# A change to a kernel

A Trainium2 kernel in Tile for eight cores. Each change is traced through the code before it is run; then its result is given, and at the end why.

## The inputs

From the reference program:

~~~python
kernel_name = 'mk_adj_resnorm_d4_adj_r2_b4bfcc'
~~~

The reference program's inputs, by name, type and shape, before any split over the cores:

~~~text
x: bfloat16 [128, 128, 128]
adj: bfloat16 [128, 128]
L0_gnn_Wg0: bfloat16 [128, 128]
L0_gnn_bg0: bfloat16 [128]
L0_gnn_Wg1: bfloat16 [128, 128]
L0_gnn_bg1: bfloat16 [128]
L0_gnn_Wih: bfloat16 [4, 512, 128]
L0_gnn_Whh: bfloat16 [4, 512, 128]
L0_gnn_bih: bfloat16 [4, 512]
L0_gnn_bhh: bfloat16 [4, 512]
L1_gnn_W: bfloat16 [128, 384]
L2_gnn_W1: bfloat16 [256, 128]
L2_gnn_b1: bfloat16 [256]
L2_gnn_g1: bfloat16 [256]
L2_gnn_be1: bfloat16 [256]
L2_gnn_W2: bfloat16 [128, 256]
L2_gnn_b2: bfloat16 [128]
L2_gnn_g2: bfloat16 [128]
L2_gnn_be2: bfloat16 [128]
L3_gnn_W: bfloat16 [3, 128, 128]
L3_gnn_bias: bfloat16 [128]
~~~

## The kernel

This version passes the check below. Lines that stand in the diff are not repeated here, as marked.

~~~python
from concourse import mybir, bass
from concourse.kernels.custom_comms.mesh import tile_mesh_allgather_device
bf = mybir.dt.bfloat16
f32 = mybir.dt.float32
A = mybir.ActivationFunctionType
O = mybir.AluOpType
X = mybir.AxisListType.X
GROUPS = [list(range(8))]
EPS = 1e-5
NEG = -1e30
def input_shard_spec():
    return {"x": (("core_a", "core_b", "hbm"), None, None)}
def kernel(tc, ins, outs):
    nc = tc.nc
    ins = {k: v[tuple(slice(None) for _ in v.shape)] for k, v in ins.items()}
    V, S, G, T = nc.vector, nc.scalar, nc.gpsimd, nc.tensor
    with (
# ... lines 18 to 56 stand in the diff
        nc.sync.dma_start(out=w1[:], in_=ins["L2_gnn_W1"].rearrange("(a c) d -> c a d", c=128))
        w2 = cp.tile([128, 256], bf, name="w2")
        nc.sync.dma_start(out=w2[:], in_=ins["L2_gnn_W2"])
        w3 = cp.tile([128, 3, 128], bf, name="w3")
        nc.sync.dma_start(out=w3[:], in_=ins["L3_gnn_W"].rearrange("k f o -> f k o"))
        bnp = cp.tile([6, 128], bf, name="bnp")
        nc.sync.dma_start(out=bnp[0:2, :], in_=ins["L2_gnn_g1"].rearrange("(a c) -> a c", c=128))
        nc.sync.dma_start(out=bnp[2:4, :], in_=ins["L2_gnn_be1"].rearrange("(a c) -> a c", c=128))
        nc.sync.dma_start(out=bnp[4:5, :], in_=ins["L2_gnn_g2"].unsqueeze(0))
        nc.sync.dma_start(out=bnp[5:6, :], in_=ins["L2_gnn_be2"].unsqueeze(0))
        b3 = cp.tile([1, 128], bf, name="b3")
# ... lines 68 to 114 stand in the diff
                V.tensor_scalar(dst, p3[:], 0.0, None, O.max)
# ... lines 116 to 205 stand in the diff
            for b in range(4):
                V.bn_stats(st[:, b, :], src4[:, b, :])
# ... lines 208 to 274 stand in the diff
                        o0 = (bb * 4 + h) * 33
                        T.matmul(po[:, o0 : o0 + 33], pT[h][:, b * 128 : (b + 1) * 128], va[:, b, h, :], start=(bb == 0 and h == 0), stop=(bb == 1 and h == 3))
                pov = po[:, 0:264].rearrange("p (a c) -> p a c", c=33)
                rc = wp.tile([128, 8], f32, name="rc")
# ... lines 279 to 285 stand in the diff
                    O.add,
# ... lines 287 to 333 stand in the diff
        V.memset(ones1[:], 1.0)
        an = cp.tile([128, 128], f32, name="an")
        anT = cp.tile([128, 128], f32, name="anT")
        V.tensor_tensor(an[:], adj[:], ident[:], O.add)
        V.tensor_tensor(anT[:], adjT[:], ident[:], O.add)
        ad = cp.tile([128, 128], f32, name="ad")
        V.tensor_tensor(ad[:], adj[:], ident[:], O.mult)
        dg = cp.tile([128, 4], f32, name="dg")
        V.reduce_sum(dg[:, 0:1], an[:], axis=X)
        V.reduce_sum(dg[:, 1:2], anT[:], axis=X)
        V.reduce_sum(dg[:, 2:3], ad[:], axis=X)
        deg = cp.tile([128, 1], f32, name="deg")
        V.tensor_tensor(deg[:], dg[:, 0:1], dg[:, 1:2], O.add)
        deg2 = cp.tile([128, 1], f32, name="deg2")
        V.tensor_tensor(deg2[:], deg[:], dg[:, 2:3], O.subtract)
        V.tensor_scalar(deg2[:], deg2[:], -1.0, None, O.add)
        dinv = cp.tile([128, 1], f32, name="dinv")
# ... lines 351 to 363 stand in the diff
        T.transpose(pw[:, 384:512], w2[:, 128:256], ident[:])
# ... lines 365 to 371 stand in the diff
        V.tensor_tensor(a3[:, 0, :], adjT[:], ident[:], O.mult)
        G.affine_select(out=a3[:, 1, :], in_=adjT[:], compare_op=O.is_gt, fill=0.0, base=0, pattern=[[-1, 128]], channel_multiplier=1)
# ... lines 374 to 391 stand in the diff
                V.bn_aggr(mv[:, k, :], stats[:, k, :, :].rearrange("p a b -> p (a b)"))
            snd = cp.tile([128, nh, 2], f32, name="snd" + tag)
            V.tensor_copy(snd[:, :, 0], mv[:, :, 0])
            V.tensor_tensor(snd[:, :, 1], mv[:, :, 0], mv[:, :, 0], O.mult)
            V.tensor_tensor(snd[:, :, 1], snd[:, :, 1], mv[:, :, 1], O.add)
            rcv = cp.tile([128, 8, nh * 2], f32, name="rcv" + tag)
            tile_mesh_allgather_device(
                tc, rcv[:], snd[:].rearrange("p a b -> p (a b)"), "R p f -> S p R f", replica_groups=GROUPS
            )
            sm = cp.tile([128, nh, 2], f32, name="sm" + tag)
            V.tensor_reduce(sm[:].rearrange("p a b -> p (a b)"), rcv[:].rearrange("p r f -> p f r"), X, O.add)
            V.tensor_scalar(sm[:], sm[:], 0.125, None, O.mult)
            ve = cp.tile([128, nh], f32, name="bve" + tag)
            V.tensor_tensor(ve[:], sm[:, :, 0], sm[:, :, 0], O.mult)
            V.tensor_tensor(ve[:], sm[:, :, 1], ve[:], O.subtract)
            V.tensor_scalar(ve[:], ve[:], 0.0, EPS, O.max, O.add)
            rs = cp.tile([128, nh], f32, name="brs" + tag)
            G.tensor_tensor(rs[:], ve[:], nhalf[:, 0:nh], O.pow)
            return mv, sm, rs
        mv1, sm1, rs1 = combine(st1, 2, "1")
        sc1 = cp.tile([128, 2], f32, name="sc1")
        V.tensor_tensor(sc1[:], rs1[:], bnc[:, 0:2], O.mult)
        bi1 = cp.tile([128, 2], f32, name="bi1")
        V.tensor_tensor(bi1[:], sm1[:, :, 0], sc1[:], O.mult)
        V.tensor_tensor(bi1[:], bnc[:, 2:4], bi1[:], O.subtract)
        nb1 = cp.tile([128, 2], f32, name="nb1")
        V.tensor_scalar(nb1[:], bi1[:], -1.0, None, O.mult)
        st2 = cp.tile([128, 1, 4, 6], f32, name="st2")
        oT = cp.tile([128, 16, 128], bf, name="oT")
        pos = []
        for q in range(4):
            hb = []
            for hf in range(2):
                pz = misc()
                T.matmul(pz[:], w1T[:, hf * 128 : (hf + 1) * 128], aT[:, 4 * q : 4 * q + 4, :].rearrange("p a b -> p (a b)"), start=True, stop=True)
                hq = wp.tile([128, 512], bf, name="hq", tag=f"hq{hf}")
                if hf == 0:
                    S.activation(hq[:], pz[:], A.Relu, bias=bi1[:, 0:1], scale=sc1[:, 0:1])
                else:
                    V.tensor_scalar(hq[:], pz[:], sc1[:, 1:2], nb1[:, 1:2], O.mult, O.max)
                hb.append(hq)
            po = misc()
            pos.append(po[:])
            for hf in range(2):
                T.matmul(pos[q], w2T[:, hf, :], hb[hf][:], start=(hf == 0), stop=(hf == 1))
            V.bn_stats(st2[:, 0, q, :], pos[q])
        mv2, sm2, rs2 = combine(st2, 1, "2")
        nlm = cp.tile([128, 1], f32, name="nlm")
        V.tensor_scalar(nlm[:], mv2[:, 0, 0:1], -1.0, None, O.mult)
        for q in range(4):
            S.activation(oT[:, 4 * q : 4 * q + 4, :].rearrange("p a b -> p (a b)"), pos[q], A.Identity, bias=nlm[:])
        sc2 = cp.tile([128, 1], f32, name="sc2")
        V.tensor_tensor(sc2[:], rs2[:], bnc[:, 4:5], O.mult)
        bi2 = cp.tile([128, 1], f32, name="bi2")
        V.tensor_tensor(bi2[:], sm2[:, :, 0], mv2[:, 0, 0:1], O.subtract)
        V.tensor_tensor(bi2[:], bi2[:], sc2[:], O.mult)
        V.tensor_tensor(bi2[:], bnc[:, 5:6], bi2[:], O.subtract)
        d2 = cp.tile([128, 128], bf, name="d2")
        V.tensor_scalar(d2[:], cen[:], sc2[:], None, O.mult)
        b2 = cp.tile([128, 128], bf, name="b2")
        V.tensor_copy(b2[:], bi2[:].to_broadcast([128, 128]))
        outb = cp.tile([128, 16, 128], bf, name="outb")
        every = cp.tile([128, 4, 8, 512], bf, name="every")
        for q in range(4):
            qs = slice(4 * q, 4 * q + 4)
            py = misc()
            T.matmul(py[:], ident[:], x2[:, qs, :].rearrange("p a b -> p (a b)"), start=True, stop=False)
            T.matmul(py[:], b2[:], cen4[:].rearrange("p a b -> p (a b)"), start=False, stop=False)
            for b in range(4):
                T.matmul(py[:, b * 128 : (b + 1) * 128], oT[:, 4 * q + b, :], d2[:], start=False, stop=(b == 3))
            py4 = py[:].rearrange("p (a b) -> p a b", b=128)
            mv, rstd = ln_stats(py4, "3")
            x3 = wp.tile([128, 4, 128], bf, name="x3")
            V.tensor_tensor(x3[:], py4, rstd[:].unsqueeze(2).to_broadcast([128, 4, 128]), O.mult)
            yk = wp.tile([128, 4, 3, 128], bf, name="yk")
            for bp in range(2):
                for bb in range(2):
                    pk = misc()
                    T.matmul(pk[:, 0:384], x3[:, bp * 2 + bb, :], a3[:].rearrange("p a b -> p (a b)"), start=True, stop=True)
                    eng = S.copy if bb == 0 else V.tensor_copy
                    eng(yk[:, 2 * bp + bb, :, :].rearrange("p k i -> p (k i)"), pk[:, 0:384])
            po = misc()
            T.matmul(po[:], ident[:], x3[:].rearrange("p a b -> p (a b)"), start=True, stop=False)
            T.matmul(po[:], ones1[:], b34[:].rearrange("p a b -> p (a b)"), start=False, stop=False)
            for b in range(4):
                for k in range(3):
                    T.matmul(po[:, b * 128 : (b + 1) * 128], yk[:, b, k, :], w3[:, k, :], start=False, stop=(b == 3 and k == 2))
            po4 = po[:].rearrange("p (a b) -> p a b", b=128)
            mv, rstd = ln_stats(po4, "4")
            nms = wp.tile([128, 4], f32, name="nms")
            V.tensor_tensor(nms[:], mv[:, :, 0], rstd[:], O.mult)
            V.tensor_scalar(nms[:], nms[:], -1.0, None, O.mult)
            for b in range(4):
                if b % 2 == 0:
                    S.activation(outb[:, 4 * q + b, :], po4[:, b, :], A.Identity, bias=nms[:, b : b + 1], scale=rstd[:, b : b + 1])
                else:
                    V.tensor_scalar(outb[:, 4 * q + b, :], po4[:, b, :], mv[:, b, 0:1], rstd[:, b : b + 1], O.subtract, O.mult)
            tile_mesh_allgather_device(
                tc, every[:, q, :, :], outb[:, qs, :].rearrange("p a b -> p (a b)"), "R p f -> S p R f", replica_groups=GROUPS
            )
            for r in range(8):
                (nc.sync, nc.scalar)[r % 2].dma_start(
                    out=outs[0][r * 16 + 4 * q : r * 16 + 4 * q + 4, :, :].rearrange("b t d -> t b d"),
                    in_=every[:, q, r, :].rearrange("p (a b) -> p a b", b=128),
                )
~~~

## The check

Each version is built for the chip and then run in the instruction-level simulator with its race detector on. The run must end, and the outputs must be finite and agree with the reference within bounds. A version can fail by a data race, a semaphore race, a deadlock, NaN or inf, wrong values, a read of memory that it has not written, or a refusal by the build. The simulator fills memory that was never written with NaN and refuses most reads of bytes that still belong to an earlier tile. Tile gives a tile its slot at its first write; tiles of one tag take their slots in the order in which the code first writes them, while other ready work may be reordered; a deadlock over slots is found when the kernel is built.

## Change 1, to the kernel above

~~~diff
--- before.py
+++ after.py
@@ -18,39 +18,48 @@
         tc.sbuf_pool(name="const", bufs=1) as cp,
         tc.sbuf_pool(name="work", bufs=2) as wp,
         tc.sbuf_pool(name="lp", bufs=1) as lp,
-        tc.sbuf_pool(name="w4", bufs=4) as w4,
-        tc.psum_pool(name="pm", bufs=8) as pm,
+        tc.psum_pool(name="pg", bufs=4) as pgp,
+        tc.psum_pool(name="pl", bufs=1) as plp,
     ):
+        def pgt(dt=f32, n=512):
+            return pgp.tile([128, n], dt, name="pg", tag="pg")
+        def plt(k, dt=f32, n=512):
+            return plp.tile([128, n], dt, name=f"pl{k}", tag=f"pl{k}")
+        turn = [0]
+        def pla(dt=f32, n=512):
+            turn[0] += 1
+            return plt(turn[0] % 4, dt, n)
         def misc(dt=f32, n=512):
-            return pm.tile([128, n], dt, name="misc", tag="misc")
+            turn[0] += 1
+            return pgt(dt, n) if turn[0] % 2 else plt(turn[0] // 2 % 4, dt, n)
         adj = cp.tile([128, 128], bf, name="adj")
         nc.sync.dma_start(out=adj[:], in_=ins["adj"])
         x = cp.tile([128, 16, 128], bf, name="x")
-        def load_x(q):
-            nc.sync.dma_start(
+        def load_x(eng, q):
+            eng.dma_start(
                 out=x[:, 4 * q : 4 * q + 4, :], in_=ins["x"][4 * q : 4 * q + 4].rearrange("b t d -> t b d")
             )
-        load_x(0)
+        load_x(nc.sync, 0)
         wg = cp.tile([128, 2, 128], bf, name="wg")
         bg = cp.tile([1, 2, 128], bf, name="bg")
         nc.scalar.dma_start(out=wg[:, 0, :], in_=ins["L0_gnn_Wg0"])
         nc.scalar.dma_start(out=bg[:, 0, :], in_=ins["L0_gnn_bg0"].unsqueeze(0))
-        nc.scalar.dma_start(out=bg[:, 1, :], in_=ins["L0_gnn_bg1"].unsqueeze(0))
-        nc.scalar.dma_start(out=wg[:, 1, :], in_=ins["L0_gnn_Wg1"])
         wih_d = ins["L0_gnn_Wih"].rearrange("p r h -> (p r) h")
         whh_d = ins["L0_gnn_Whh"].rearrange("p r h -> (p r) h")
+        nc.scalar.dma_start(out=wg[:, 1, :], in_=ins["L0_gnn_Wg1"])
+        nc.scalar.dma_start(out=bg[:, 1, :], in_=ins["L0_gnn_bg1"].unsqueeze(0))
         wi1 = cp.tile([128, 4, 128], bf, name="wi1")
-        nc.scalar.dma_start(out=wi1[:], in_=wih_d[0:512, :].rearrange("(g u) h -> u g h", u=128))
-        bl = cp.tile([16, 2, 128], bf, name="bl")
-        nc.scalar.dma_start(out=bl[:, 0, :], in_=ins["L0_gnn_bih"].rearrange("p (g u) -> (p g) u", u=128))
-        nc.scalar.dma_start(out=bl[:, 1, :], in_=ins["L0_gnn_bhh"].rearrange("p (g u) -> (p g) u", u=128))
-        load_x(1)
+        nc.sync.dma_start(out=wi1[:], in_=wih_d[0:512, :].rearrange("(u k) h -> u k h", k=4))
+        bl = cp.tile([8, 4, 128], bf, name="bl")
+        nc.scalar.dma_start(out=bl[0:4, :, :], in_=ins["L0_gnn_bih"].rearrange("p (g u) -> g p u", u=128))
+        nc.scalar.dma_start(out=bl[4:8, :, :], in_=ins["L0_gnn_bhh"].rearrange("p (g u) -> g p u", u=128))
+        load_x(nc.sync, 1)
         wih = cp.tile([128, 12, 128], bf, name="wih")
         whh = cp.tile([128, 12, 128], bf, name="whh")
-        load_x(2)
         nc.sync.dma_start(out=wih[:], in_=wih_d[512:2048, :].rearrange("(u k) h -> u k h", k=12))
-        load_x(3)
+        load_x(nc.sync, 2)
         nc.sync.dma_start(out=whh[:], in_=whh_d[512:2048, :].rearrange("(u k) h -> u k h", k=12))
+        load_x(nc.sync, 3)
         wqkv = cp.tile([128, 384], bf, name="wqkv")
         nc.sync.dma_start(out=wqkv[:], in_=ins["L1_gnn_W"])
         w1 = cp.tile([128, 2, 128], bf, name="w1")
@@ -68,47 +77,50 @@
         nc.sync.dma_start(out=b3[:], in_=ins["L3_gnn_bias"].unsqueeze(0))
         S.preload_act_table(A.Exp)
         ident = cp.tile([128, 128], bf, name="ident")
-        V.memset(ident[:], 0.0)
+        G.memset(ident[:], 0.0)
         G.affine_select(out=ident[:], in_=ident[:], compare_op=O.not_equal, fill=1.0, base=0, pattern=[[-1, 128]], channel_multiplier=1)
         onec = cp.tile([128, 1], bf, name="onec")
         V.memset(onec[:], 1.0)
         nhalf = cp.tile([128, 16], f32, name="nhalf")
         V.memset(nhalf[:], -0.5)
+        ind = cp.tile([8, 4, 512], bf, name="ind")
+        V.memset(ind[:], 0.0)
+        for base in (1, 5, -3):
+            G.affine_select(out=ind[:], in_=ind[:], compare_op=O.not_equal, fill=1.0, base=base, pattern=[[1, 4], [0, 512]], channel_multiplier=-1)
+        SLOT = {1: 0, 2: 1, 3: 2, 0: 3}
+        GATE = [1, 2, 3, 0]
         adjT = cp.tile([128, 128], bf, name="adjT")
-        pt = misc(bf, 1024)
+        pt = pgt(bf, 1024)
         T.transpose(pt[:, 0:128], adj[:], ident[:])
         V.tensor_copy(adjT[:], pt[:, 0:128])
         rs4 = cp.tile([1, 4, 128], bf, name="rs4")
-        pr = misc()
+        pr = pgt()
         T.matmul(pr[0:1, 0:128], onec[:], adjT[:], start=True, stop=True)
         V.tensor_copy(rs4[:], pr[0:1, 0:128].unsqueeze(1).to_broadcast([1, 4, 128]))
         bg4 = cp.tile([1, 4, 128], bf, name="bg4")
         V.tensor_copy(bg4[:], bg[:, 0, :].unsqueeze(1).to_broadcast([1, 4, 128]))
-        hT = [cp.tile([128, 8, 128], bf, name=f"hT{k}") for k in range(2)]
+        hT = [cp.tile([128, 4, 128], bf, name=f"hT{k}") for k in range(4)]
         def gcn(q):
-            p0 = misc()
+            p0 = pgt()
             for b in range(4):
                 T.matmul(p0[:, b * 128 : (b + 1) * 128], x[:, 4 * q + b, :], adjT[:], start=(b == 0), stop=(b == 3))
             a0 = wp.tile([128, 512], bf, name="a0")
             V.tensor_copy(a0[:], p0[:])
-            p1 = misc()
+            p1 = pgt()
             T.matmul(p1[:], rs4[:, 0, :], bg4[:].rearrange("p a b -> p (a b)"), start=True, stop=False)
             for b in range(4):
                 T.matmul(p1[:, b * 128 : (b + 1) * 128], a0[:, b * 128 : (b + 1) * 128], wg[:, 0, :], start=False, stop=(b == 3))
             h1 = wp.tile([128, 512], bf, name="h1")
-            if q < 2:
-                S.activation(h1[:], p1[:], A.Relu)
-            else:
-                V.tensor_scalar(h1[:], p1[:], 0.0, None, O.max)
-            p2 = misc()
+            S.activation(h1[:], p1[:], A.Relu)
+            p2 = pgt()
             for b in range(4):
                 T.matmul(p2[:, b * 128 : (b + 1) * 128], h1[:, b * 128 : (b + 1) * 128], adjT[:], start=(b == 0), stop=(b == 3))
             a1 = wp.tile([128, 512], bf, name="a1")
             V.tensor_copy(a1[:], p2[:])
-            p3 = misc()
+            p3 = pgt()
             T.matmul(p3[:], bg[:, 1, :], rs4[:].rearrange("p a b -> p (a b)"), start=True, stop=False)
             T.matmul(p3[:], wg[:, 1, :], a1[:], start=False, stop=True)
-            dst = hT[q // 2][:, 4 * (q % 2) : 4 * (q % 2) + 4, :].rearrange("p a b -> p (a b)")
+            dst = hT[q][:].rearrange("p a b -> p (a b)")
             if q < 2:
                 S.activation(dst, p3[:], A.Relu)
             else:
@@ -116,90 +128,100 @@
         wi1T = cp.tile([128, 4, 128], bf, name="wi1T")
         wihT = cp.tile([128, 12, 128], bf, name="wihT")
         whhT = cp.tile([128, 12, 128], bf, name="whhT")
-        bias = cp.tile([128, 16], f32, name="bias")
         def prep1():
-            p = misc(bf, 1024)
-            for g in range(4):
-                T.transpose(p[:, g * 128 : (g + 1) * 128], wi1[:, g, :], ident[:])
-            S.copy(wi1T[:].rearrange("p a b -> p (a b)"), p[:, 0:512])
-            pb = misc()
-            T.matmul(pb[:, 0:16], bl[:, 0, :], ident[0:16, 0:16], start=True, stop=False)
-            T.matmul(pb[:, 0:16], bl[:, 1, :], ident[0:16, 0:16], start=False, stop=True)
-            for g in range(4):
-                V.tensor_scalar(bias[:, g::4], pb[:, g:16:4], 1.0 if g == 2 else 0.5, None, O.mult)
+            V.tensor_scalar(blg[:], bl[:], gsc[:], None, O.mult)
+            p = pgt(bf, 1024)
+            for k in range(4):
+                T.transpose(p[:, k * 128 : (k + 1) * 128], wi1[:, k, :], ident[:])
+            S.copy(wi1T[:].rearrange("p a b -> p (a b)").rearrange("p (u k) -> p k u", k=4), p[:, 0:512].rearrange("p (a b) -> p a b", b=128))
+            V.tensor_scalar(wi1T[:, 2, :], wi1T[:, 2, :], 2.0, None, O.mult)
+        blg = cp.tile([8, 4, 128], bf, name="blg")
+        gsc = cp.tile([8, 1], f32, name="gsc")
+        V.memset(gsc[:], 1.0)
+        for base in (-2, -6):
+            G.affine_select(out=gsc[:], in_=gsc[:], compare_op=O.not_equal, fill=2.0, base=base, pattern=[[0, 1]], channel_multiplier=1)
         def prep2():
             for dst, src in ((wihT, wih), (whhT, whh)):
                 dv = dst[:].rearrange("p a b -> p (a b)").rearrange("p (u k) -> p k u", k=12)
                 for k0 in (0, 8):
                     n = min(8, 12 - k0)
-                    p = misc(bf, 1024)
+                    p = pgt(bf, 1024)
                     for j in range(n):
                         T.transpose(p[:, j * 128 : (j + 1) * 128], src[:, k0 + j, :], ident[:])
                     S.copy(dv[:, k0 : k0 + n, :], p[:, : n * 128].rearrange("p (a b) -> p a b", b=128))
-        def act_gate(out, ps, g, p):
-            S.activation(out, ps, A.Tanh, bias=bias[:, (p - 1) * 4 + g : (p - 1) * 4 + g + 1], scale=1.0 if g == 2 else 0.5)
-        def half_plus(eng, t):
-            eng.tensor_scalar(t, t, 0.5, 0.5, O.mult, O.add)
+                V.tensor_scalar(dst[:, 2::4, :], dst[:, 2::4, :], 2.0, None, O.mult)
         def ltile(n, name):
-            pool = wp if name[0:2] in ("c_", "hs") else lp
-            return pool.tile([128, n], bf, name=name, tag=name)
-        def lstm1(q):
-            hh = hT[q // 2][:, 4 * (q % 2) : 4 * (q % 2) + 4, :].rearrange("p a b -> p (a b)")
-            sfx = f"_{q % 2 + 2 * (q // 2)}"
-            gt = {}
-            for g in (0, 2, 3):
-                ps = misc()
-                T.matmul(ps[:], wi1T[:, g, :], hh, start=True, stop=True)
-                gt[g] = ltile(512, f"p{g}" + sfx)
-                act_gate(gt[g][:], ps[:], g, 1)
-            half_plus(V, gt[0][:])
-            half_plus(G, gt[3][:])
-            c = ltile(512, "pc" + sfx)
-            V.tensor_tensor(c[:], gt[0][:], gt[2][:], O.mult)
-            tcn = ltile(512, "pt" + sfx)
-            S.activation(tcn[:], c[:], A.Tanh)
-            V.tensor_tensor(hh, gt[3][:], tcn[:], O.mult)
-        def lstm(hf):
-            for p in range(2, 5):
-                nw = 128 // p
-                n = 8 * nw
-                cc = hs = None
-                for s in range(p):
-                    xin = hT[hf][:, :, s : s + p * (nw - 1) + 1 : p]
-                    order = [0, 2] + ([1] if s else []) + [3]
-                    gt = ltile(4 * 512, f"g_{hf}")
-                    slot = {0: 0, 1: 1, 3: 2, 2: 3}
-                    gv = {g: gt[:, slot[g] * n : slot[g] * n + n] for g in range(4)}
-                    ps = None
-                    per = 512 // n
-                    for j, g in enumerate(order):
-                        if j % per == 0:
-                            ps = misc()
-                        o = ps[:, (j % per) * n : (j % per) * n + n]
-                        kk = (p - 2) * 4 + g
-                        T.matmul(o.rearrange("p (a b) -> p a b", b=nw), wihT[:, kk, :], xin, start=(j % per == 0), stop=(s == 0), skip_group_check=True)
-                        if s:
-                            T.matmul(o, whhT[:, kk, :], hs[:, :n], start=False, stop=True, skip_group_check=True)
-                        act_gate(gv[g], o, g, p)
-                    half_plus(V, gt[:, 0 : (2 * n if s else n)])
-                    half_plus(G, gv[3])
-                    c = ltile(512, f"c_{hf}")
-                    if s == 0:
-                        V.tensor_tensor(c[:, :n], gv[0], gv[2], O.mult)
-                    else:
-                        ig = ltile(512, f"ig_{hf}")
-                        V.tensor_tensor(ig[:, :n], gv[0], gv[2], O.mult)
-                        fc = ltile(512, f"fc_{hf}")
-                        V.tensor_tensor(fc[:, :n], gv[1], cc[:, :n], O.mult)
-                        V.tensor_tensor(c[:, :n], fc[:, :n], ig[:, :n], O.add)
-                    cc = c
-                    tcn = ltile(512, f"tc_{hf}")
-                    S.activation(tcn[:, :n], c[:, :n], A.Tanh)
-                    if s < p - 1:
-                        hs = ltile(512, f"hs_{hf}")
-                        V.tensor_tensor(hs[:, :n], gv[3], tcn[:, :n], O.mult)
-                    else:
-                        V.tensor_tensor(xin, gv[3].rearrange("p (a b) -> p a b", b=nw), tcn[:, :n].rearrange("p (a b) -> p a b", b=nw), O.mult)
+            return lp.tile([128, n], bf, name=name, tag=name)
+        def gates(q, p, s, xin, hs, n, gt, ps, slots):
+            k0, m = slots[0], len(slots)
+            lo = ps[:, : m * n]
+            shape = lambda a: a.rearrange("p (a b) -> p a b", b=n // 4)
+            T.matmul(lo.rearrange("p (m n) -> p m n", n=n), blg[:, p - 1, :], ind[:, k0 : k0 + m, :n], start=True, stop=False, skip_group_check=True)
+            for j, sl in enumerate(slots):
+                o = ps[:, j * n : j * n + n]
+                kk = (p - 2) * 4 + GATE[sl]
+                w = wi1T[:, GATE[sl], :] if p == 1 else wihT[:, kk, :]
+                T.matmul(shape(o), w, xin, start=False, stop=(s == 0), skip_group_check=True)
+            if s:
+                for j, sl in enumerate(slots):
+                    T.matmul(ps[:, j * n : j * n + n], whhT[:, (p - 2) * 4 + GATE[sl], :], hs, start=False, stop=True, skip_group_check=True)
+            S.activation(gt[:, k0 * n : (k0 + m) * n], lo, A.Tanh, scale=0.5)
+        def lstm(q, p):
+            nw = 128 // p
+            n = 4 * nw
+            C = hs = None
+            for s in range(p):
+                xin = hT[q][:, :, s : s + p * (nw - 1) + 1 : p]
+                gt = ltile(2048, f"gt{q}")
+                order = list(range(0 if s else 1, 4))
+                per = 512 // n
+                for j in range(0, len(order), per):
+                    gates(q, p, s, xin, hs, n, gt, plt(q) if j == 0 else pgt(), order[j : j + per])
+                gv = [gt[:, k * n : k * n + n] for k in range(4)]
+                G.tensor_scalar(gv[2], gv[2], 0.5, 0.5, O.mult, O.add)
+                Cn = wp.tile([128, 512], bf, name=f"C{q}", tag=f"C{q}")[:, :n]
+                if s == 0:
+                    V.scalar_tensor_tensor(Cn, gv[3], 1.0, gv[1], O.add, O.mult)
+                else:
+                    u = ltile(256, f"u{q}")[:, :n]
+                    w = ltile(256, f"w{q}")[:, :n]
+                    V.scalar_tensor_tensor(u, gv[0], 1.0, C, O.add, O.mult)
+                    V.scalar_tensor_tensor(w, gv[3], 1.0, gv[1], O.add, O.mult)
+                    V.scalar_tensor_tensor(Cn, u, 0.5, w, O.mult, O.add)
+                C = Cn
+                tcn = ltile(512, f"tc{q}")[:, :n]
+                S.activation(tcn, C, A.Tanh, scale=0.5)
+                if s < p - 1:
+                    hs = wp.tile([128, 256], bf, name=f"hs{q}", tag=f"hs{q}")[:, :n]
+                    V.tensor_tensor(hs, gv[2], tcn, O.mult)
+                else:
+                    V.tensor_tensor(xin, gv[2].rearrange("p (a b) -> p a b", b=nw), tcn.rearrange("p (a b) -> p a b", b=nw), O.mult)
+        cen = cp.tile([128, 128], bf, name="cen")
+        xm = cp.tile([128, 16], f32, name="xm")
+        xc = cp.tile([128, 16, 128], bf, name="xc")
+        mask4 = cp.tile([128, 4, 128], bf, name="mask4")
+        maskT4 = cp.tile([128, 4, 128], bf, name="maskT4")
+        sel = cp.tile([128, 4, 128], bf, name="sel")
+        nm = [cp.tile([128, 128], bf, name=f"nm{k}") for k in range(2)]
+        vaug = [cp.tile([128, 4, 4, 33], bf, name=f"vaug{k}") for k in range(4)]
+        def prep_attn():
+            V.tensor_scalar(cen[:], ident[:], -1.0 / 128, None, O.add)
+            for m, a, nme in ((mask4, adj, "mk0"), (maskT4, adjT, "mk1")):
+                mk = cp.tile([128, 128], bf, name=nme)
+                V.tensor_scalar(mk[:], a[:], 0.0, NEG, O.is_equal, O.mult)
+                V.tensor_copy(m[:], mk[:].unsqueeze(1).to_broadcast([128, 4, 128]))
+            G.memset(sel[:], 0.0)
+            for h in range(4):
+                G.affine_select(out=sel[:], in_=sel[:], compare_op=O.not_equal, fill=1.0, base=-32 * h, pattern=[[-1, 4], [0, 128]], channel_multiplier=1)
+            for k in range(2):
+                G.memset(nm[k][:], 0.0)
+            for k in range(4):
+                G.memset(vaug[k][:], 1.0)
+        def center(q):
+            ks = slice(4 * q, 4 * q + 4)
+            V.tensor_reduce(xm[:, ks], x[:, ks, :], X, O.add)
+            G.tensor_scalar(xm[:, ks], xm[:, ks], -1.0 / 128, None, O.mult)
+            G.tensor_tensor(xc[:, ks, :], x[:, ks, :], xm[:, ks].unsqueeze(2).to_broadcast([128, 4, 128]), O.add)
         def ln_stats(src4, name):
             st = wp.tile([128, 4, 6], f32, name="st", tag="st" + name)
             mv = wp.tile([128, 4, 2], f32, name="mv", tag="mv" + name)
@@ -208,67 +230,76 @@
             for b in range(4):
                 V.bn_aggr(mv[:, b, :], st[:, b, :])
             ve = wp.tile([128, 4], f32, name="ve", tag="ve" + name)
-            V.tensor_scalar(ve[:], mv[:, :, 1], EPS, None, O.add)
+            G.tensor_scalar(ve[:], mv[:, :, 1], EPS, None, O.add)
             rstd = wp.tile([128, 4], f32, name="rstd", tag="rstd" + name)
             G.tensor_tensor(rstd[:], ve[:], nhalf[:, 0:4], O.pow)
             return mv, rstd
         x2 = cp.tile([128, 16, 128], bf, name="x2")
+        aT = cp.tile([128, 16, 128], bf, name="aT")
+        st1 = cp.tile([128, 2, 4, 6], f32, name="st1")
         def attn(q):
+            P = pla if q == 2 else pgt
             qs = slice(4 * q, 4 * q + 4)
-            py = misc()
+            py = P()
             T.matmul(py[:], ident[:], xc[:, qs, :].rearrange("p a b -> p (a b)"), start=True, stop=False)
             for b in range(4):
-                T.matmul(py[:, b * 128 : (b + 1) * 128], hT[q // 2][:, 4 * (q % 2) + b, :], cen[:], start=False, stop=(b == 3))
+                T.matmul(py[:, b * 128 : (b + 1) * 128], hT[q][:, b, :], cen[:], start=False, stop=(b == 3))
             py4 = py[:].rearrange("p (a b) -> p a b", b=128)
             mv, rstd = ln_stats(py4, "1")
-            x1 = wp.tile([128, 4, 128], bf, name="x1")
+            x1 = wp.tile([128, 4, 128], bf, name="x1", tag=f"x1_{q}")
             V.tensor_tensor(x1[:], py4, rstd[:].unsqueeze(2).to_broadcast([128, 4, 128]), O.mult)
-            px = misc(bf, 1024)
+            yield
+            px = P(bf, 1024)
             for b in range(4):
                 T.transpose(px[:, b * 128 : (b + 1) * 128], x1[:, b, :], ident[:])
             x1T = wp.tile([128, 512], bf, name="x1T")
             V.tensor_copy(x1T[:], px[:, 0:512])
             qk = []
             for j in range(2):
-                pq = misc()
+                pq = P()
                 T.matmul(pq[:], wqkv[:, j * 128 : (j + 1) * 128], x1T[:], start=True, stop=True)
                 qt = wp.tile([128, 512], bf, name="qk", tag=f"qk{j}")
                 S.copy(qt[:], pq[:])
                 qk.append(qt)
-            pv = misc()
+            pv = P()
             for b in range(4):
                 T.matmul(pv[:, b * 128 : (b + 1) * 128], x1T[:, b * 128 : (b + 1) * 128], wqkv[:, 256:384], start=(b == 0), stop=(b == 3))
-            va = vaug[q % 2]
+            va = vaug[q]
             S.copy(va[:].rearrange("p a b c -> p (a b) c")[:, :, 0:32], pv[:].rearrange("p (a c) -> p a c", c=32))
-            nm = wp.tile([128, 16], bf, name="nm")
-            for h in range(4):
-                r = slice(32 * h, 32 * h + 32)
-                ps = misc()
+            yield
+            def scores(m4, l, r, more):
+                ps = [P() for _ in range(4)]
+                for h in range(4):
+                    T.matmul(ps[h][:], ident[:], m4[:].rearrange("p a b -> p (a b)"), start=True, stop=False, skip_group_check=True)
                 for b in range(4):
                     bs = slice(b * 128, (b + 1) * 128)
-                    T.matmul(ps[:, bs], qk[0][r, bs], qk[1][r, bs], start=(b == 0), stop=False)
-                T.matmul(ps[:], ident[:], mask4[:].rearrange("p a b -> p (a b)"), start=False, stop=True)
-                V.tensor_reduce(nm[:, 4 * h : 4 * h + 4], ps[:].rearrange("p (b j) -> p b j", j=128), X, O.max, negate=True)
-            pn = misc(bf, 1024)
-            T.transpose(pn[0:16, 0:128], nm[:], ident[:])
-            nt = nmT[q % 2]
-            V.tensor_copy(nt[0:16, :], pn[0:16, 0:128])
+                    for h in range(4):
+                        hr = slice(32 * h, 32 * h + 32)
+                        T.matmul(ps[h][:, bs], l[hr, bs], r[hr, bs], start=False, stop=not more, skip_group_check=True)
+                return ps
+            nmq = nm[q % 2]
+            for h, ps in enumerate(scores(mask4, qk[0], qk[1], False)):
+                V.tensor_reduce(nmq[:, 32 * h : 32 * h + 4], ps[:].rearrange("p (b j) -> p b j", j=128), X, O.max, negate=True)
+            yield
+            pn = P(bf, 1024)
+            T.transpose(pn[:, 0:128], nmq[:], ident[:])
+            nt = wp.tile([128, 128], bf, name="nt")
+            V.tensor_copy(nt[:], pn[:, 0:128])
+            ps = scores(maskT4, qk[1], qk[0], True)
+            for b in range(4):
+                bs = slice(b * 128, (b + 1) * 128)
+                for h in range(4):
+                    hr = slice(32 * h, 32 * h + 32)
+                    T.matmul(ps[h][:, bs], sel[hr, b, :], nt[hr, :], start=False, stop=True, skip_group_check=True)
             pT = []
             for h in range(4):
-                r = slice(32 * h, 32 * h + 32)
-                ps = misc()
-                for b in range(4):
-                    bs = slice(b * 128, (b + 1) * 128)
-                    T.matmul(ps[:, bs], qk[1][r, bs], qk[0][r, bs], start=(b == 0), stop=False)
-                T.matmul(ps[:], ident[:], maskT4[:].rearrange("p a b -> p (a b)"), start=False, stop=False)
-                for b in range(4):
-                    T.matmul(ps[:, b * 128 : (b + 1) * 128], sel[:, h * 4 + b, :], nt[:], start=False, stop=(b == 3))
                 t = wp.tile([128, 512], bf, name="pT", tag=f"pT{h}")
-                S.activation(t[:], ps[:], A.Exp, scale=32.0**-0.5)
+                S.activation(t[:], ps[h][:], A.Exp, scale=32.0**-0.5)
                 pT.append(t)
+            yield
             y2 = wp.tile([128, 4, 128], bf, name="y2")
             for bp in range(2):
-                po = misc()
+                po = P()
                 for bb in range(2):
                     b = bp * 2 + bb
                     for h in range(4):
@@ -279,7 +310,7 @@
                 V.reciprocal(rc[:], pov[:, :, 32])
                 at = wp.tile([128, 8, 32], bf, name="at")
                 V.tensor_tensor(at[:], pov[:, :, 0:32], rc[:].unsqueeze(2).to_broadcast([128, 8, 32]), O.mult)
-                V.tensor_tensor(
+                (V if q == 3 else G).tensor_tensor(
                     y2[:, 2 * bp : 2 * bp + 2, :].rearrange("p a b -> p (a b)"),
                     at[:].rearrange("p a b -> p (a b)"),
                     x1[:, 2 * bp : 2 * bp + 2, :].rearrange("p a b -> p (a b)"),
@@ -287,47 +318,34 @@
                 )
             mv, rstd = ln_stats(y2[:], "2")
             for b in range(4):
-                V.tensor_scalar(x2[:, 4 * q + b, :], y2[:, b, :], mv[:, b, 0:1], rstd[:, b : b + 1], O.subtract, O.mult)
+                (G if q < 3 and b < 2 else V).tensor_scalar(x2[:, 4 * q + b, :], y2[:, b, :], mv[:, b, 0:1], rstd[:, b : b + 1], O.subtract, O.mult)
+            yield
+            pg = P()
+            for b in range(4):
+                T.matmul(pg[:, b * 128 : (b + 1) * 128], x2[:, 4 * q + b, :], ahT[:], start=(b == 0), stop=(b == 3))
+            aq = aT[:, 4 * q : 4 * q + 4, :].rearrange("p a b -> p (a b)")
+            S.copy(aq, pg[:])
+            for hf in range(2):
+                pz = P()
+                T.matmul(pz[:], w1T[:, hf * 128 : (hf + 1) * 128], aq, start=True, stop=True)
+                V.bn_stats(st1[:, hf, q, :], pz[:])
+            yield
         gcn(0)
         prep1()
-        lstm1(0)
+        lstm(0, 1)
         gcn(1)
-        lstm1(1)
+        lstm(1, 1)
         prep2()
-        lstm(0)
-        cen = cp.tile([128, 128], bf, name="cen")
-        V.tensor_scalar(cen[:], ident[:], -1.0 / 128, None, O.add)
-        xs = cp.tile([128, 16], f32, name="xs")
-        xm = cp.tile([128, 16], f32, name="xm")
-        xc = cp.tile([128, 16, 128], bf, name="xc")
-        for k in range(2):
-            ks = slice(8 * k, 8 * k + 8)
-            V.tensor_reduce(xs[:, ks], x[:, ks, :], X, O.add)
-            V.tensor_scalar(xm[:, ks], xs[:, ks], -1.0 / 128, None, O.mult)
-            G.tensor_tensor(xc[:, ks, :], x[:, ks, :], xm[:, ks].unsqueeze(2).to_broadcast([128, 8, 128]), O.add)
-        mask4 = cp.tile([128, 4, 128], bf, name="mask4")
-        maskT4 = cp.tile([128, 4, 128], bf, name="maskT4")
-        for m, a, nme in ((mask4, adj, "mk0"), (maskT4, adjT, "mk1")):
-            mk = cp.tile([128, 128], bf, name=nme)
-            V.tensor_scalar(mk[:], a[:], 0.0, NEG, O.is_equal, O.mult)
-            V.tensor_copy(m[:], mk[:].unsqueeze(1).to_broadcast([128, 4, 128]))
-        sel = cp.tile([128, 16, 128], bf, name="sel")
-        G.memset(sel[:], 0.0)
-        G.affine_select(out=sel[:], in_=sel[:], compare_op=O.not_equal, fill=1.0, base=0, pattern=[[-1, 16], [0, 128]], channel_multiplier=1)
-        nmT = [cp.tile([128, 128], bf, name=f"nmT{k}") for k in range(2)]
-        vaug = [cp.tile([128, 4, 4, 33], bf, name=f"vaug{k}") for k in range(2)]
-        for k in range(2):
-            G.memset(nmT[k][:], 0.0)
-            G.memset(vaug[k][:], 1.0)
-        attn(0)
-        attn(1)
         gcn(2)
-        lstm1(2)
+        lstm(2, 1)
         gcn(3)
-        lstm1(3)
-        lstm(1)
-        attn(2)
-        attn(3)
+        lstm(3, 1)
+        for q in range(4):
+            for p in (2, 3, 4):
+                lstm(q, p)
+        prep_attn()
+        for q in range(4):
+            center(q)
         cen4 = cp.tile([128, 4, 128], bf, name="cen4")
         V.tensor_copy(cen4[:], cen[:].unsqueeze(1).to_broadcast([128, 4, 128]))
         ones1 = cp.tile([1, 128], bf, name="ones1")
@@ -351,13 +369,13 @@
         G.tensor_tensor(dinv[:], deg2[:], nhalf[:, 0:1], O.pow)
         t1 = cp.tile([128, 128], bf, name="t1")
         V.tensor_scalar(t1[:], an[:], dinv[:], None, O.mult)
-        pa = misc(bf, 1024)
+        pa = pgt(bf, 1024)
         T.transpose(pa[:, 0:128], t1[:], ident[:])
         ahT = cp.tile([128, 128], bf, name="ahT")
         V.tensor_scalar(ahT[:], pa[:, 0:128], dinv[:], None, O.mult)
         w1T = cp.tile([128, 256], bf, name="w1T")
         w2T = cp.tile([128, 2, 128], bf, name="w2T")
-        pw = misc(bf, 1024)
+        pw = pgt(bf, 1024)
         T.transpose(pw[:, 0:128], w1[:, 0, :], ident[:])
         T.transpose(pw[:, 128:256], w1[:, 1, :], ident[:])
         T.transpose(pw[:, 256:384], w2[:, 0:128], ident[:])
@@ -365,7 +383,7 @@
         V.tensor_copy(w1T[:], pw[:, 0:256])
         V.tensor_copy(w2T[:].rearrange("p a b -> p (a b)"), pw[:, 256:512])
         bnc = cp.tile([128, 6], f32, name="bnc")
-        pn = misc(bf, 1024)
+        pn = pgt(bf, 1024)
         T.transpose(pn[:, 0:6], bnp[:], ident[0:6, 0:6])
         V.tensor_copy(bnc[:], pn[:, 0:6])
         a3 = cp.tile([128, 3, 128], bf, name="a3")
@@ -374,18 +392,11 @@
         G.affine_select(out=a3[:, 2, :], in_=adjT[:], compare_op=O.is_gt, fill=0.0, base=0, pattern=[[1, 128]], channel_multiplier=-1)
         b34 = cp.tile([1, 4, 128], bf, name="b34")
         V.tensor_copy(b34[:], b3[:].unsqueeze(1).to_broadcast([1, 4, 128]))
-        aT = cp.tile([128, 16, 128], bf, name="aT")
-        st1 = cp.tile([128, 2, 4, 6], f32, name="st1")
-        for q in range(4):
-            pg = misc()
-            for b in range(4):
-                T.matmul(pg[:, b * 128 : (b + 1) * 128], x2[:, 4 * q + b, :], ahT[:], start=(b == 0), stop=(b == 3))
-            aq = aT[:, 4 * q : 4 * q + 4, :].rearrange("p a b -> p (a b)")
-            S.copy(aq, pg[:])
-            for hf in range(2):
-                pz = misc()
-                T.matmul(pz[:], w1T[:, hf * 128 : (hf + 1) * 128], aq, start=True, stop=True)
-                V.bn_stats(st1[:, hf, q, :], pz[:])
+        run = [attn(q) for q in range(4)]
+        for t in range(9):
+            for q in range(4):
+                if 0 <= t - q < 6:
+                    next(run[q])
         def combine(stats, nh, tag):
             mv = cp.tile([128, nh, 2], f32, name="bmv" + tag)
             for k in range(nh):
~~~

### Trace

1. Hunks in order.
 - Pools: `pm` (8 banks, one tag) and `w4` go. `pg` (4 slots, tag `pg`) and `pl` (bufs=1, tags `pl0`..`pl3`) come in, with `pgt`, `plt`, `pla`, `misc` and the counter `turn`.
 - Loads: `wi1` becomes "(u k)", and `bl` becomes [8,4,128] filled by two DMAs.
 - Constants: `ind`, `GATE`, `hT` as four tiles. `gcn` draws from `pgt`.
 - LSTM: `blg`, `gsc`, `gates`, and one `lstm(q, p)` with tags `gt{q}`, `C{q}`, `u{q}`, `w{q}`, `tc{q}`, `hs{q}`.
 - Attention: `prep_attn`, `center`, `attn` as a generator with six yields, `scores` over four PSUM tiles, new `sel`, `nm`, `nt`. `aT`/`st1` work moves into it.
 - Main order: LSTMs first, then `prep_attn`, `center`, and a skewed loop `for t in range(9)`. `pa`, `pw`, `pn` take `pgt`.
 - The code after `combine` is unchanged but calls the new `misc`.

2. Does `ind` pick the right bias rows? `base=1` fills p = k+1: (0,1), (1,2), (2,3), (3,4). `base=5` fills p = k+5: 5, 6, 7. `base=-3` fills (3,0). Slot 0 thus sums rows 1 and 5, slot 1 rows 2 and 6, slot 2 rows 3 and 7, slot 3 rows 0 and 4. With `GATE = [1, 2, 3, 0]` that is bih plus bhh of the right gate, since `bl[g, p, u]` and `bl[4+g, p, u]` hold them. `gsc` is 2 at partitions 2 and 6, which is gate 2. The memset precedes the selects on `ind`, and `blg` is written in `prep1()` before the first `lstm`.

3. Weight order. `p[:, k*128+u]` is row 4u+k of Wih, and the copy goes to flat position 4u+k of `wi1T`, so `wi1T[:, g, :]` is gate g. Gate 2 is doubled there, and by `dst[:, 2::4, :]` in the others. The common `scale=0.5` therefore gives tanh(x/2) for i, f, o and tanh(x) for g.

4. LSTM algebra. C stands for 2c: `(gv[3]+1)*gv[1]` is 2·i·g; `u` is (2f)(2c), halved to 2fc; tanh takes 0.5·C. These agree with the old recurrence.

5. Bank shapes in `gates`. p=1: n=512, one slot per tile. p=2: n=256, two. p=3: nw=42, n=168, three, 504 columns. p=4: n=128, four. Every matmul stays within 512 fp32, the per-matmul bank limit in the Trainium skill's PSUM page. `start=True` comes once per tile, over all of `lo`; the later matmuls accumulate. `hs` and `u` hold 256 columns and are used only for p ≥ 2.

6. LSTM slots. `C{q}` has two slots, and the old C is last read by `u` of the next step. `gt{q}` has one, whose last reader is the multiply by `gv[2]` before the next step needs it. No tile waits on work that comes after it.

7. Attention values. `sel[p, b, :]` is 1 at p = 32h+b; `nmq` is written at columns 32h..32h+3 and transposed whole, its other columns zeroed by `G.memset(nm[k][:], 0.0)`. Row 32h+b of `nt` is the negated maximum that is wanted. Each score bank `ps[h]` receives one 32-row tile, h, besides the full-height mask product, so within one `scores` call two different 32-row tiles never share a bank.

8. Attention slots. Six yields match `0 <= t - q < 6`, with t up to 8 for q=3. No PSUM tile crosses a yield. `qk` of q=0 is last read in its stage 3 at t=3, and q=2 writes the third `qk` in that same t but later in the code, so two slots serve. `pT`, `nm` and `vaug` likewise. In stage 3 the fourth score tile reuses the slot of `pn`, which is freed by `V.tensor_copy(nt[:], pn[:, 0:128])`; this needs no later work.

9. Now the tail, where `pos` keeps four PSUM tiles alive across a loop. Which slots do they hold under the new `misc`? The state of `turn` is needed. Only `pla` and `misc` raise it. All earlier `misc` calls became `pgt` or `P`, and `P = pla if q == 2 else pgt`. So only attn(2) counts: `py` 1; `px`, two `pq`, `pv` 4; scores 4; `pn` 1 and scores 4; `po` 2; `pg` and two `pz` 3. The total is 19.

10. Running the `pz`/`po` loop from turn 19, by `pgt(dt, n) if turn[0] % 2 else plt(turn[0] // 2 % 4, dt, n)`:
 - q=0: turn 20 pz → `pl2`; 21 pz → `pg`; 22 po → 11 % 4 = 3, `pl3`.
 - q=1: 23 pz → `pg`; 24 pz → `pl0`; 25 po → `pg`.
 - q=2: 26 pz → `pl1`; 27 pz → `pg`; 28 po → 14 % 4 = 2, `pl2`.
 - q=3: 29 pz → `pg`; 30 pz → 15 % 4 = 3, `pl3`; 31 po → `pg`.
 `pos[0]` and the second `pz` of q=3 share the tag `pl3`, whose pool says `bufs=1`.

11. Can `pos[0]` be released before turn 30's first write? Its last reader is `S.activation(oT[...], pos[q], A.Identity, bias=nlm[:])`, with q=0. `nlm` comes from `mv2`, made by `V.bn_aggr(mv[:, k, :], stats[:, k, :, :]...)` over all four rows of `st2`. Row 3 is `V.bn_stats(st2[:, 0, 3, :], pos[3])`; `pos[3]` sums `w2T[:, hf, :]` with `hb[hf]`, and `hb[1]` is made by `V.tensor_scalar(hq[:], pz[:], ...)` from turn 30's `pz`. So that `pz` waits for the slot of `pos[0]`, and the release of `pos[0]` waits for that `pz`. The cycle is closed.

12. Could reordering open it? The activation on `pos[0]` truly needs row 3 of `st2`, so no order frees `pl3` earlier. Writing turn 30's tile before `pos[0]` is excluded, because tiles of one tag are first written in code order; it would also need nothing from q=0 to help. In the old code all these tiles shared eight rotating slots, with at most four held, so `pz` always found one. `pg` holds only turns 25 and 31 and is not short.

13. The other places, briefly. The GpSimd moves (the memset of `ident`, the scaling of `xm`, `ve`, the y2 sum, part of x2), and `gv[2]`, which was on GpSimd before, touch SBUF tiles only, so the no-PSUM rule is kept. In the last q loop each `misc` tile dies within its iteration, after `oT` has been written.

14. Weighing: the arithmetic, bias rows, shapes and attention slots hold. The single fault is the `pl3` cycle between `pos[0]` and the second `pz` of q=3, certain on every schedule because the count 19 is fixed when the code is traced. The build's slot allocation should meet it before anything runs. The forecast is a deadlock over slots.

Verdict before the run: it deadlocks (chance of passing: 3 in 100).

### Result

The version deadlocked.

~~~text
concourse.bass_interp.DeadlockException: Deadlock detected!
Tile pl3_2071 (needed by I-2072, InstMatmult from kernel.py::437) is waiting for a slot of tag 'pl3' (without tag= or offset=, a tile's tag is its name) of pool 'pl' (bufs=1); all of that tag's slots are held by pl3_2039.
If the tiles on a line above must be live at the same time, raise bufs= for their tag or give some of them another tag.
Core 0, ins I-2074, InstTensorScalarPtr from kernel.py::442 deadlocked waiting for instruction I-2072, InstMatmult from kernel.py::437 to complete in instruction I-2074
Core 0, ins I-2077, InstMatmult from kernel.py::447 deadlocked waiting for instruction I-2074, InstTensorScalarPtr from kernel.py::442 to complete in instruction I-2077
Core 0, ins I-2078, InstBNStats from kernel.py::448 deadlocked waiting for instruction I-2077, InstMatmult from kernel.py::447 to complete in instruction I-2078
Core 0, ins I-2080, InstBNStatsAggregate from kernel.py::403 deadlocked waiting for instruction I-2078, InstBNStats from kernel.py::448 to complete in instruction I-2080
Core 0, ins I-2082, InstTensorCopy from kernel.py::405 deadlocked waiting for instruction I-2080, InstBNStatsAggregate from kernel.py::403 to complete in instruction I-2082
Core 0, ins I-2083, InstTensorTensor from kernel.py::406 deadlocked waiting for instruction I-2080, InstBNStatsAggregate from kernel.py::403 to complete in instruction I-2083
Core 0, ins I-2084, InstTensorTensor from kernel.py::407 deadlocked waiting for instruction I-2080, InstBNStatsAggregate from kernel.py::403 to complete in instruction I-2084
Core 0, ins I-2084, InstTensorTensor from kernel.py::407 deadlocked waiting for instruction I-2083, InstTensorTensor from kernel.py::406 to complete in instruction I-2084
Core 0, ins I-2090, InstRemoteDMABroadcastHostgenTriggerAnt from custom_comms/mesh.py::144 deadlocked waiting for instruction I-2082, InstTensorCopy from kernel.py::405 to complete in instruction I-2090
[cut]
~~~

## Trying a fix

Steps 9 to 11 found it: `pl3_2071`, wanted by I-2072 at line 437, is turn 30's `pz`, and `pl3_2039` is `pos[0]`. Each `pos[q]` needs a slot of its own, and every `pz` a slot outside those.

~~~diff
--- before.py
+++ after.py
@@ -434,5 +434,5 @@
             hb = []
             for hf in range(2):
-                pz = misc()
+                pz = pgt()
                 T.matmul(pz[:], w1T[:, hf * 128 : (hf + 1) * 128], aT[:, 4 * q : 4 * q + 4, :].rearrange("p a b -> p (a b)"), start=True, stop=True)
                 hq = wp.tile([128, 512], bf, name="hq", tag=f"hq{hf}")
@@ -442,5 +442,5 @@
                     V.tensor_scalar(hq[:], pz[:], sc1[:, 1:2], nb1[:, 1:2], O.mult, O.max)
                 hb.append(hq)
-            po = misc()
+            po = plt(q)
             pos.append(po[:])
             for hf in range(2):
~~~

The four `pos` tiles take `pl0` to `pl3`, once each, and the eight `pz` tiles rotate through the four `pg` slots, each freed by its `hq` write. PSUM stays at eight banks. The last loop's `misc` tiles wait only for the `oT` activations, which need nothing later. What remains is a fault that the deadlock hid, in the rewritten LSTM or attention values; the recount of both found none, so a pass is likely. Chance of passing: 88 in 100.

The patched version passed the check.

The run confirms that the deadlock is gone, and under the check no second fault showed; the patched version was not run on a chip. The patch cures the fault, giving up `misc`'s alternation here: eight `pz` tiles share four `pg` slots. "every `pz` a slot outside those" is too strict, since only turn 30 collided; `pg`, `pl0` or `pl1` there would do, while `pl2` is held by `pos[2]`. "wait only for the `oT` activations" is false: the last loop's tiles also wait for one another's slots.

## Why change 1 failed

The deciding rule, that a tile waits until its tag's slot is released, is stated by the message. The activation that reads `pos[0]` is not in the printed part of the message and is taken from the kernel's code. Before the change, all these tiles shared the eight slots of `misc`, so the four that held `pos` tiles left room for each `pz`.

On a chip. The build stops while the instructions are being ordered, so no program exists and nothing reaches a chip.

The trace in hindsight. Steps 9 to 11 decided it, and a recount gives the same numbers.

Three statements are false. Step 8 puts `vaug` with the tiles that two slots serve, but q=2 writes its `va` in stage 1 at t=3, while q=0 still reads its own in stage 4 at t=4; the code is right because `vaug` has four tiles, one for each q. Step 12 says "`pg` holds only turns 25 and 31"; turns 21, 23, 27 and 29 take `pg` as well. Of the six, 25 and 31 alone (`pos[1]` and `pos[3]`) stay held, so four slots suffice and the conclusion is unaffected. Step 9 says that all earlier `misc` calls became `pgt` or `P`; those of the LSTM became `plt(q) if j == 0 else pgt()`. `plt` does not raise `turn`, so the count of 19 stands.

The pass of the patched version, which keeps the rest, fits the conclusions of steps 2 to 8 and 13 under the check. The trace named no second fault, and the run showed none.

To carry over. When a change splits one rotating tag into several tags with `bufs=1` picked by a call counter, count the calls and list which tag each tile held across a loop gets. Then check that no later tile of that tag is needed before the held one's last reader can run.
